# A change to a kernel

A Trainium2 kernel in raw Bass. Each change is traced through the code before it is run; then its result is given, and at the end why.

## The inputs

From the reference program:

~~~python
kernel_name = 'mk_flamingo_gated_d1_seqx_r8_09de60'
~~~

The reference program's inputs, by name, type and shape:

~~~text
x: float32 [8, 256, 256]
ctx_2048: float32 [8, 64, 256]
itok_Sx4_0_63: int32 [256, 4]
g_xattn: float32 [1]
g_ffn: float32 [1]
L0_xattn_desc_router: float32 [64, 256]
L0_xattn_W_q: float32 [256, 256]
L0_xattn_b_q: float32 [256]
L0_ffn_gate_W_packed: int32 [2048, 128]
L0_ffn_gate_scales: float32 [2048, 8]
L0_ffn_up_W_packed: int32 [2048, 128]
L0_ffn_up_scales: float32 [2048, 8]
L0_ffn_down_W_packed: int32 [256, 1024]
L0_ffn_down_scales: float32 [256, 64]
~~~

## The kernel

This version passes the check below.

~~~python
from contextlib import ExitStack
import concourse.bass as bass
from concourse import mybir
ALU = mybir.AluOpType
ACT = mybir.ActivationFunctionType
F32 = mybir.dt.float32
F32R = mybir.dt.float32r
F16 = mybir.dt.float16
I32 = mybir.dt.int32
U32 = mybir.dt.uint32
P = 128
LN_EPS = 1e-5
MASKED = -3.0e38
GELU_CUBIC = 0.044715
GELU_SCALE = 0.7978845608028654
FP4_MASK = 0x8E008E00 - (1 << 32)
FP4_SHIFT = 16384.0
def build_program(
    nc: bass.Bass,
    x: bass.AP,
    ctx_sets: bass.AP,
    token_sets: bass.AP,
    g_xattn: bass.AP,
    g_ffn: bass.AP,
    router: bass.AP,
    w_q: bass.AP,
    b_q: bass.AP,
    gate_packed: bass.AP,
    gate_scales: bass.AP,
    up_packed: bass.AP,
    up_scales: bass.AP,
    down_packed: bass.AP,
    down_scales: bass.AP,
    out: bass.AP,
):
    BATCH, SEQ, D = x.shape
    SETS = ctx_sets.shape[1]
    PICKS = token_sets.shape[1]
    MLP = gate_packed.shape[0]
    KT = D // P
    TILES = BATCH * SEQ // P
    CT = 4
    CHUNKS = TILES // CT
    TOK = CT * P
    HALVES = SEQ // P
    CB = CT // HALVES
    ST = HALVES * P
    UNITS = MLP // P
    CODES = 3 * D // 2
    WU = 3 * D
    BLK = 32
    SU = WU // BLK
    PG = 2
    PRING = 4
    RING = 2
    SCORE_SCALE = float(D) ** -0.5
    assert KT == 2 and HALVES == 2 and UNITS % RING == 0 and down_packed.shape[0] == D
    LEAD = 2
    DECODE_LEAD = 3
    LAG = 2
    STATS_1, CENTER_1, TURN_1, SCORE, WEIGH, TURN_PROBS, ATTEND, STATS_2, CENTER_2, TURN_2 = 0, 1, 2, 3, 4, 5, 6, 7, 8, 9
    SEQ_BEGIN = (0, 5)
    AT_OUT = (12, 15)
    x_v = x.rearrange("b (h p) d -> p (b h) d", p=P)
    out_v = out.rearrange("b (h p) d -> p (b h) d", p=P)
    ctx_v = ctx_sets.rearrange("b n d -> n b d")
    with ExitStack() as stack:
        def sb(name, shape, dt=F32):
            return stack.enter_context(nc.sbuf_tensor(name, shape, dt))
        def psum(name, shape):
            return stack.enter_context(nc.psum_tensor(name, shape, F32))
        def sem(name):
            return stack.enter_context(nc.semaphore(name))
        x_sb = sb("x_sb", [P, TILES, D])
        ctx_sb = sb("ctx_sb", [SETS, BATCH, D])
        tok_sb = sb("tok_sb", [P, HALVES, PICKS], I32)
        tok_f = sb("tok_f", [P, HALVES, PICKS])
        router_sb = sb("router_sb", [SETS, D])
        bq_sb = sb("bq_sb", [P, KT])
        router_t = sb("router_t", [P, KT, SETS])
        score_w = sb("score_w", [P, KT, SETS])
        iota_i = sb("iota_i", [P, SETS], I32)
        iota_f = sb("iota_f", [P, SETS])
        allowed = sb("allowed", [P, HALVES, SETS])
        score_bias = sb("score_bias", [P, HALVES, SETS])
        gates_in = sb("gates_in", [P, 2])
        gates = sb("gates", [P, 2])
        half_gate = sb("half_gate", [P, 2])
        ident = sb("ident", [P, P])
        minus_half = sb("minus_half", [P, HALVES])
        stats = sb("stats", [P, CB, HALVES, 6])
        mean_var = sb("mean_var", [P, CB, HALVES, 2])
        var_eps = sb("var_eps", [P, CB, HALVES])
        rstd = sb("rstd", [P, CB, HALVES])
        shift = sb("shift", [P, CB, HALVES])
        normed = sb("normed", [P, CB, HALVES, D])
        ln1_t = sb("ln1_t", [P, CB, KT, ST])
        scores = sb("scores", [P, CB, HALVES, SETS])
        top8 = sb("top8", [P, CB, HALVES, 8])
        top8_at = sb("top8_at", [P, CB, HALVES, 8], U32)
        top2_at = sb("top2_at", [P, CB, HALVES, 2])
        lead = sb("lead", [P, CB, HALVES])
        lead_tanh = sb("lead_tanh", [P, CB, HALVES])
        w_first = sb("w_first", [P, CB, HALVES])
        w_second = sb("w_second", [P, CB, HALVES])
        probs_a = sb("probs_a", [P, HALVES, SETS])
        probs_b = sb("probs_b", [P, HALVES, SETS])
        probs = sb("probs", [P, CB, HALVES, SETS])
        probs_t = sb("probs_t", [SETS, CB, ST])
        out_t = sb("out_t", [P, KT, TOK])
        packed = sb("packed", [P, PRING, CODES], I32)
        scales_sb = sb("scales_sb", [P, UNITS, SU])
        high_codes = sb("high_codes", [P, CODES], I32)
        code_bits = sb("code_bits", [P, CODES], I32)
        w_nat = sb("w_nat", [P, 2, WU])
        w_hi = sb("w_hi", [P, UNITS, WU], F32R)
        w_lo = sb("w_lo", [P, UNITS, WU], F32R)
        xt_hi = sb("xt_hi", [P, CHUNKS, KT, TOK], F32R)
        xt_lo = sb("xt_lo", [P, CHUNKS, KT, TOK], F32R)
        act = sb("act", [P, RING, TOK])
        half_gu = sb("half_gu", [P, 2, TOK])
        wq_sb = half_gu[:, 0, :].rearrange("p (k d) -> p k d", k=KT)
        bq_wide = half_gu[:, 1, 0:KT * P].rearrange("p (k e) -> p k e", k=KT)
        act_hi = sb("act_hi", [P, RING, TOK], F32R)
        act_lo = sb("act_lo", [P, 2, TOK], F32R)
        gate_ps = psum("gate_ps", [P, 2, TOK])
        up_ps = psum("up_ps", [P, 2, TOK])
        acc_ps = psum("acc_ps", [P, KT, TOK])
        misc_ps = psum("misc_ps", [P, 2, TOK])
        x_loaded = [sem(f"x_loaded{b}") for b in range(CB)]
        x_rest_loaded = sem("x_rest_loaded")
        ctx_loaded = sem("ctx_loaded")
        ctx_rest_loaded = sem("ctx_rest_loaded")
        router_loaded = sem("router_loaded")
        small_loaded = sem("small_loaded")
        wq_loaded = sem("wq_loaded")
        scales_loaded = sem("scales_loaded")
        packed_loaded = [sem(f"packed_loaded{g}") for g in range(UNITS // PG)]
        stored = sem("stored")
        ident_made = sem("ident_made")
        iota_made = sem("iota_made")
        minus_half_made = sem("minus_half_made")
        setup = sem("setup")
        bq_spread = sem("bq_spread")
        router_turned = sem("router_turned")
        router_copied = sem("router_copied")
        score_w_done = sem("score_w_done")
        score_w_copied = sem("score_w_copied")
        gates_ready = sem("gates_ready")
        lined_up = sem("lined_up")
        unpacked = sem("unpacked")
        scaled = sem("scaled")
        unit_turned = sem("unit_turned")
        hi_stored = sem("hi_stored")
        lo_stored = sem("lo_stored")
        attn = sem("attn")
        var_ready = sem("var_ready")
        rstd_ready = sem("rstd_ready")
        shift_ready = sem("shift_ready")
        normed_ready = sem("normed_ready")
        ln1_turned = sem("ln1_turned")
        ln1_copied = sem("ln1_copied")
        scores_done = sem("scores_done")
        scores_read = sem("scores_read")
        lead_ready = sem("lead_ready")
        lead_tanh_ready = sem("lead_tanh_ready")
        probs_ready = sem("probs_ready")
        probs_turned = sem("probs_turned")
        probs_copied = sem("probs_copied")
        attended = sem("attended")
        x_updated = sem("x_updated")
        ln2_turned = sem("ln2_turned")
        xt_hi_ready = sem("xt_hi_ready")
        xt_lo_ready = sem("xt_lo_ready")
        gate_done = sem("gate_done")
        up_done = sem("up_done")
        squared = sem("squared")
        cubic_done = sem("cubic_done")
        tanh_done = sem("tanh_done")
        halved = sem("halved")
        gated_up = sem("gated_up")
        inter_done = sem("inter_done")
        inter_hi = sem("inter_hi")
        inter_lo = sem("inter_lo")
        down_done = sem("down_done")
        acc_copied = sem("acc_copied")
        out_turned = sem("out_turned")
        out_ready = sem("out_ready")
        def turned_unit(u):
            return (gate_ps, up_ps, misc_ps)[min(u, LEAD)]
        def next_sequences(c, n, stage):
            return [(c + 1) * CB + i for i in range(CB) if c + 1 < CHUNKS and n == SEQ_BEGIN[i] + stage]
        LN_COUNT = {(0, 0): 1, (1, 0): 2, (0, 1): 3, (1, 1): 4}
        for c in range(CHUNKS):
            for n in range(UNITS):
                for ln, stage in ((0, STATS_1), (1, STATS_2)):
                    for b in next_sequences(c, n, stage):
                        LN_COUNT[b, ln] = len(LN_COUNT) + 1
        block = stack.enter_context(nc.Block())
        @block.sync
        def _(sp):
            def load_x(b0, b1, done):
                t = slice(b0 * HALVES, b1 * HALVES)
                sp.dma_start(x_sb[:, t, :], x_v[:, t, :]).then_inc(done, 16)
            def load_packed(g):
                at = g * PG % PRING
                ring = slice(at, at + PG)
                units = slice(g * PG * P, (g + 1) * PG * P)
                if g * PG >= PRING:
                    sp.wait_ge(unpacked, (g + 1) * PG - PRING)
                for m, src in ((0, gate_packed), (1, up_packed)):
                    sp.dma_start(packed[:, ring, m * P:(m + 1) * P],
                                 src[units, :].rearrange("(u p) j -> p u j", p=P)).then_inc(packed_loaded[g], 16)
                half = P // 2
                for a in range(KT):
                    sp.dma_start(packed[:, ring, 2 * P + a * half:2 * P + (a + 1) * half],
                                 down_packed[a * P:(a + 1) * P, g * PG * half:(g + 1) * PG * half]
                                 .rearrange("p (u j) -> p u j", u=PG)).then_inc(packed_loaded[g], 16)
            load_x(0, 1, x_loaded[0])
            load_x(1, 2, x_loaded[1])
            sp.dma_start(router_sb[:, :], router).then_inc(router_loaded, 16)
            sp.dma_start(tok_sb[:, :, :], token_sets.rearrange("(h p) k -> p h k", p=P)).then_inc(small_loaded, 16)
            sp.dma_start(wq_sb[:, :, :], w_q.rearrange("(k p) d -> p k d", p=P)).then_inc(wq_loaded, 16)
            sp.dma_start(bq_sb[:, :], b_q.rearrange("(k p) -> p k", p=P),
                         allow_slow_non_contiguous=True).then_inc(small_loaded, 16)
            for i, g in enumerate((g_xattn, g_ffn)):
                sp.dma_start(gates_in[:, i:i + 1],
                             g.rearrange("(a b) -> a b", a=1).to_broadcast([P, 1])).then_inc(small_loaded, 16)
            load_packed(0)
            for m, src in ((0, gate_scales), (1, up_scales)):
                sp.dma_start(scales_sb[:, :, m * D // BLK:(m + 1) * D // BLK],
                             src.rearrange("(u p) b -> p u b", p=P)).then_inc(scales_loaded, 16)
            q = P // BLK
            for a in range(KT):
                at = 2 * D // BLK + a * q
                sp.dma_start(scales_sb[:, :, at:at + q],
                             down_scales[a * P:(a + 1) * P, :].rearrange("p (u b) -> p u b", b=q)).then_inc(scales_loaded, 16)
            sp.dma_start(ctx_sb[:, 0:CB, :], ctx_v[:, 0:CB, :]).then_inc(ctx_loaded, 16)
            load_packed(1)
            load_x(CB, BATCH, x_rest_loaded)
            sp.dma_start(ctx_sb[:, CB:BATCH, :], ctx_v[:, CB:BATCH, :]).then_inc(ctx_rest_loaded, 16)
            for g in range(PRING // PG, UNITS // PG):
                load_packed(g)
            for b in range(2 * CHUNKS):
                sp.wait_ge(out_ready, b + 1)
                t = slice(b * HALVES, (b + 1) * HALVES)
                sp.dma_start(out_v[:, t, :], x_sb[:, t, :]).then_inc(stored, 16)
            sp.wait_ge(stored, 16 * 2 * CHUNKS)
        @block.gpsimd
        def _(pool):
            pool.memset(ident[:, :], 0.0).then_inc(ident_made, 1)
            pool.iota(iota_i[:, :], [[1, SETS]], base=0, channel_multiplier=0).then_inc(iota_made, 1)
            pool.wait_ge(ident_made, 1)
            pool.affine_select(out=ident[:, :], in_=ident[:, :], compare_op=ALU.not_equal, fill=1.0, base=0,
                               pattern=[[-1, P]], channel_multiplier=1).then_inc(ident_made, 1)
            pool.memset(minus_half[:, :], -0.5).then_inc(minus_half_made, 1)
            def scale_unit(u):
                if u == 0:
                    pool.wait_ge(scales_loaded, 16 * 4)
                pool.wait_ge(unpacked, u + 1)
                if u >= 2:
                    pool.wait_ge(unit_turned, u - 1)
                codes = code_bits[:, :].bitcast(F16).rearrange("p (b k) -> p b k", k=BLK)
                w = w_nat[:, u % 2, :].rearrange("p (b k) -> p b k", k=BLK)
                s = scales_sb[:, u, :].unsqueeze(2).to_broadcast([P, SU, BLK])
                pool.tensor_tensor(w, codes, s, ALU.mult).then_inc(scaled, 1)
            def root(b, ln):
                pool.wait_ge(var_ready, LN_COUNT[b, ln])
                if (b, ln) == (0, 0):
                    pool.wait_ge(minus_half_made, 1)
                if b >= CB or ln > 0:
                    pool.wait_ge(normed_ready, LN_COUNT[(b, 0) if ln else (b - CB, 1)])
                pool.tensor_tensor(rstd[:, b % CB, :], var_eps[:, b % CB, :], minus_half[:, :],
                                   ALU.pow).then_inc(rstd_ready, 1)
            def low_part(s):
                pool.wait_ge(inter_hi, s + 1)
                if s >= 2:
                    pool.wait_ge(down_done, s - 1)
                pool.tensor_tensor(act_lo[:, s % 2, :], act[:, s % RING, :],
                                   act_hi[:, s % RING, :].bitcast(F32), ALU.subtract).then_inc(inter_lo, 1)
            root(0, 0)
            root(1, 0)
            scale_unit(0)
            scale_unit(1)
            root(0, 1)
            root(1, 1)
            scale_unit(2)
            for c in range(CHUNKS):
                for n in range(UNITS):
                    if c * UNITS + n >= 1:
                        low_part(c * UNITS + n - 1)
                    if c == 0 and n + DECODE_LEAD < UNITS:
                        scale_unit(n + DECODE_LEAD)
                    for b in next_sequences(c, n, STATS_1):
                        root(b, 0)
                    for b in next_sequences(c, n, STATS_2):
                        root(b, 1)
            low_part(CHUNKS * UNITS - 1)
        @block.scalar
        def _(sc):
            sc.wait_ge(router_turned, 1)
            sc.activation(router_t[:, :, :], acc_ps[:, 0, 0:KT * SETS].rearrange("p (k n) -> p k n", k=KT),
                          ACT.Copy).then_inc(router_copied, 1)
            sc.wait_ge(small_loaded, 16 * 4)
            sc.activation(gates[:, :], gates_in[:, :], ACT.Tanh).then_inc(gates_ready, 1)
            sc.wait_ge(score_w_done, 1)
            sc.activation(score_w[:, :, :], acc_ps[:, 1, 0:KT * SETS].rearrange("p (k n) -> p k n", k=KT),
                          ACT.Copy).then_inc(score_w_copied, 1)
            def unit_high(u):
                sc.wait_ge(unit_turned, u + 1)
                for b in range(2):
                    sc.activation(w_hi[:, u, b * WU // 2:(b + 1) * WU // 2], turned_unit(u)[:, b, 0:WU // 2],
                                  ACT.Copy, scale=FP4_SHIFT).then_inc(hi_stored, 1)
            def normalise(b, ln):
                sc.wait_ge(shift_ready, LN_COUNT[b, ln])
                if b >= CB or ln > 0:
                    if ln > 0:
                        sc.wait_ge(ln1_turned, b + 1)
                    else:
                        sc.wait_ge(ln2_turned, b - CB + 1)
                for h in range(HALVES):
                    i = sc.activation(normed[:, b % CB, h, :], x_sb[:, b * HALVES + h, :], ACT.Identity,
                                      bias=shift[:, b % CB, h:h + 1], scale=rstd[:, b % CB, h:h + 1])
                i.then_inc(normed_ready, 1)
            def half(b):
                return misc_ps[:, b % CB, :].rearrange("p (k t) -> p k t", k=KT)
            def ln1_out(b):
                sc.wait_ge(ln1_turned, b + 1)
                sc.activation(ln1_t[:, b % CB, :, :], half(b), ACT.Copy).then_inc(ln1_copied, 1)
            def lead_out(b):
                sc.wait_ge(lead_ready, b + 1)
                sc.activation(lead_tanh[:, b % CB, :], lead[:, b % CB, :], ACT.Tanh, scale=0.5).then_inc(lead_tanh_ready, 1)
            def probs_out(b):
                sc.wait_ge(probs_turned, b + 1)
                sc.activation(probs_t[:, b % CB, :], misc_ps[0:SETS, b % CB, 0:ST], ACT.Copy).then_inc(probs_copied, 1)
            def ln2_high(b):
                sc.wait_ge(ln2_turned, b + 1)
                at = b % CB * ST
                sc.activation(xt_hi[:, b // CB, :, at:at + ST], half(b), ACT.Copy).then_inc(xt_hi_ready, 1)
            def acc_out(c):
                sc.wait_ge(down_done, UNITS * (c + 1))
                if c > 0:
                    sc.wait_ge(out_turned, CB * c)
                for a in range(KT):
                    sc.activation(out_t[:, a, :], acc_ps[:, a, :], ACT.Copy, scale=gates[:, 1:2]).then_inc(acc_copied, 1)
            def square(s):
                sc.wait_ge(gate_done, s + 1)
                if s >= RING:
                    sc.wait_ge(inter_lo, s - RING + 1)
                sc.activation(act[:, s % RING, :], gate_ps[:, s % 2, :], ACT.Square).then_inc(squared, 1)
                if s >= 2:
                    sc.wait_ge(inter_done, s - 1)
                sc.activation(half_gu[:, s % 2, :], gate_ps[:, s % 2, :], ACT.Copy, scale=0.5).then_inc(halved, 1)
            def tanh(s):
                sc.wait_ge(cubic_done, s + 1)
                sc.activation(act[:, s % RING, :], act[:, s % RING, :], ACT.Tanh,
                              scale=2.0 * GELU_SCALE * GELU_CUBIC).then_inc(tanh_done, 1)
            def high_part(s):
                sc.wait_ge(inter_done, s + 1)
                if s >= RING:
                    sc.wait_ge(down_done, s - RING + 1)
                sc.activation(act_hi[:, s % RING, :], act[:, s % RING, :], ACT.Copy).then_inc(inter_hi, 1)
            for b in range(CB):
                normalise(b, 0)
            for b in range(CB):
                ln1_out(b)
            unit_high(0)
            for b in range(CB):
                lead_out(b)
            for b in range(CB):
                probs_out(b)
            unit_high(1)
            for b in range(CB):
                normalise(b, 1)
            for b in range(CB):
                ln2_high(b)
            for c in range(CHUNKS):
                for n in range(UNITS):
                    s = c * UNITS + n
                    square(s)
                    if s >= 1:
                        high_part(s - 1)
                    if c == 0 and LEAD <= n + 1 < UNITS:
                        unit_high(n + 1)
                    tanh(s)
                    if c > 0 and n == LAG - 1:
                        acc_out(c - 1)
                    for b in next_sequences(c, n, CENTER_1):
                        normalise(b, 0)
                    for b in next_sequences(c, n, TURN_1):
                        ln1_out(b)
                    for b in next_sequences(c, n, WEIGH - 1):
                        lead_out(b)
                    for b in next_sequences(c, n, TURN_PROBS):
                        probs_out(b)
                    for b in next_sequences(c, n, CENTER_2):
                        normalise(b, 1)
                    for b in next_sequences(c, n, TURN_2):
                        ln2_high(b)
            high_part(CHUNKS * UNITS - 1)
            acc_out(CHUNKS - 1)
        @block.vector
        def _(dve):
            chain = [0]
            def link(ins):
                chain[0] += 1
                ins.then_inc(attn, 1)
                dve.wait_ge(attn, chain[0])
            def layer_stats(b, ln):
                q = b % CB
                if ln > 0:
                    dve.wait_ge(x_updated, b + 1)
                elif b < CB:
                    dve.wait_ge(x_loaded[b], 16)
                elif b == CB:
                    dve.wait_ge(x_rest_loaded, 16)
                for h in range(HALVES):
                    i = dve.bn_stats(stats[:, q, h, :], x_sb[:, b * HALVES + h, :])
                link(i)
                for h in range(HALVES):
                    i = dve.bn_aggr(mean_var[:, q, h, :], stats[:, q, h, :])
                link(i)
                dve.tensor_scalar(var_eps[:, q, :], mean_var[:, q, :, 1], LN_EPS, None, ALU.add).then_inc(var_ready, 1)
            def center(b, ln):
                q = b % CB
                dve.wait_ge(rstd_ready, LN_COUNT[b, ln])
                dve.scalar_tensor_tensor(shift[:, q, :], mean_var[:, q, :, 0], -1.0, rstd[:, q, :],
                                         ALU.mult, ALU.mult).then_inc(shift_ready, 1)
            def pick(b):
                q = b % CB
                dve.wait_ge(scores_done, b + 1)
                dve.scalar_tensor_tensor(
                    scores[:, q, :, :].rearrange("p h n -> p (h n)"), misc_ps[:, q, 0:HALVES * SETS], SCORE_SCALE,
                    score_bias[:, :, :].rearrange("p h n -> p (h n)"), ALU.mult, ALU.add).then_inc(scores_read, 1)
                dve.wait_ge(scores_read, b + 1)
                for h in range(HALVES):
                    i = dve.max(top8[:, q, h, :], scores[:, q, h, :])
                link(i)
                dve.tensor_tensor(lead[:, q, :], top8[:, q, :, 0], top8[:, q, :, 1], ALU.subtract).then_inc(lead_ready, 1)
                for h in range(HALVES):
                    i = dve.max_index(top8_at[:, q, h, :], top8[:, q, h, :], scores[:, q, h, :])
                link(i)
                dve.tensor_copy(top2_at[:, q, :, :], top8_at[:, q, :, 0:2]).then_inc(attn, 1)
                chain[0] += 1
            def weigh(b):
                q = b % CB
                dve.wait_ge(lead_tanh_ready, b + 1)
                dve.tensor_scalar(w_first[:, q, :], lead_tanh[:, q, :], 1.0, half_gate[:, 0:1], ALU.add, ALU.mult)
                link(dve.tensor_scalar(w_second[:, q, :], lead_tanh[:, q, :], half_gate[:, 1:2], half_gate[:, 0:1],
                                       ALU.mult, ALU.add))
                for h in range(HALVES):
                    dve.tensor_scalar(probs_a[:, h, :], iota_f[:, :], top2_at[:, q, h, 0:1], w_first[:, q, h:h + 1],
                                      ALU.is_equal, ALU.mult)
                    i = dve.tensor_scalar(probs_b[:, h, :], iota_f[:, :], top2_at[:, q, h, 1:2],
                                          w_second[:, q, h:h + 1], ALU.is_equal, ALU.mult)
                link(i)
                dve.tensor_tensor(probs[:, q, :, :], probs_a[:, :, :], probs_b[:, :, :], ALU.add).then_inc(probs_ready, 1)
            def tiles(b):
                return x_sb[:, b * HALVES:(b + 1) * HALVES, :].rearrange("p t d -> p (t d)")
            def add_attention(b):
                dve.wait_ge(attended, b + 1)
                dve.tensor_tensor(tiles(b), misc_ps[:, b % CB, :], tiles(b), ALU.add).then_inc(x_updated, 1)
            def ln2_low(b):
                dve.wait_ge(xt_hi_ready, b + 1)
                at = b % CB * ST
                dve.tensor_tensor(xt_lo[:, b // CB, :, at:at + ST],
                                  misc_ps[:, b % CB, :].rearrange("p (k t) -> p k t", k=KT),
                                  xt_hi[:, b // CB, :, at:at + ST].bitcast(F32), ALU.subtract).then_inc(xt_lo_ready, 1)
            def add_output(b):
                dve.wait_ge(out_turned, b + 1)
                dve.tensor_tensor(tiles(b), misc_ps[:, b % CB, :], tiles(b), ALU.add).then_inc(out_ready, 1)
            def unpack(u, stage):
                words = packed[:, u % PRING, :]
                if stage == 0:
                    if u % PG == 0:
                        dve.wait_ge(packed_loaded[u // PG], 16 * 4)
                    dve.tensor_scalar(high_codes[:, :], words, 0xF0, 12, ALU.bitwise_and,
                                      ALU.logical_shift_left).then_inc(lined_up, 1)
                    return
                dve.wait_ge(lined_up, 3 * u + stage)
                if stage == 1:
                    dve.scalar_tensor_tensor(words, words, 0xF, high_codes[:, :], ALU.bitwise_and,
                                             ALU.bitwise_or).then_inc(lined_up, 1)
                elif stage == 2:
                    dve.scalar_tensor_tensor(words, words, 3, words, ALU.logical_shift_left,
                                             ALU.bitwise_or).then_inc(lined_up, 1)
                else:
                    if u > 0:
                        dve.wait_ge(scaled, u)
                    dve.tensor_scalar(code_bits[:, :], words, 9, FP4_MASK, ALU.logical_shift_left,
                                      ALU.bitwise_and).then_inc(unpacked, 1)
            def unit_low(u):
                dve.wait_ge(hi_stored, 2 * (u + 1))
                for b in range(2):
                    part = slice(b * WU // 2, (b + 1) * WU // 2)
                    dve.scalar_tensor_tensor(w_lo[:, u, part], turned_unit(u)[:, b, 0:WU // 2], FP4_SHIFT,
                                             w_hi[:, u, part].bitcast(F32), ALU.mult,
                                             ALU.subtract).then_inc(lo_stored, 1)
            def cubic(s):
                dve.wait_ge(halved, s + 1)
                a = act[:, s % RING, :]
                dve.scalar_tensor_tensor(a, a, 1.0 / GELU_CUBIC, half_gu[:, s % 2, :], ALU.add,
                                         ALU.mult).then_inc(cubic_done, 1)
            def gate_up(s):
                dve.wait_ge(up_done, s + 1)
                dve.wait_ge(cubic_done, s + 1)
                h = half_gu[:, s % 2, :]
                dve.tensor_tensor(h, up_ps[:, s % 2, :], h, ALU.mult).then_inc(gated_up, 1)
            def combine(s):
                dve.wait_ge(tanh_done, s + 1)
                dve.wait_ge(gated_up, s + 1)
                a = act[:, s % RING, :]
                dve.scalar_tensor_tensor(a, a, 1.0, half_gu[:, s % 2, :], ALU.add, ALU.mult).then_inc(inter_done, 1)
            step = [0]
            def setup_link(ins):
                step[0] += 1
                ins.then_inc(setup, 1)
                dve.wait_ge(setup, step[0])
            for b in range(CB):
                layer_stats(b, 0)
            dve.wait_ge(small_loaded, 16 * 4)
            dve.tensor_copy(bq_wide[:, :, :], bq_sb[:, :].unsqueeze(2).to_broadcast([P, KT, P])).then_inc(bq_spread, 1)
            center(0, 0)
            center(1, 0)
            setup_link(dve.tensor_copy(tok_f[:, :, :], tok_sb[:, :, :]))
            dve.wait_ge(iota_made, 1)
            setup_link(dve.tensor_copy(iota_f[:, :], iota_i[:, :]))
            for k in range(PICKS):
                for h in range(HALVES):
                    pick_k = tok_f[:, h, k:k + 1]
                    if k == 0:
                        i = dve.tensor_scalar(allowed[:, h, :], iota_f[:, :], pick_k, None, ALU.is_equal)
                    else:
                        i = dve.scalar_tensor_tensor(allowed[:, h, :], iota_f[:, :], pick_k, allowed[:, h, :],
                                                     ALU.is_equal, ALU.add)
                if k < 3:
                    i.then_inc(setup, 1)
                    step[0] += 1
                    unpack(0, k)
                    dve.wait_ge(setup, step[0])
                else:
                    setup_link(i)
            setup_link(dve.tensor_scalar(allowed[:, :, :], allowed[:, :, :], 0.5, MASKED, ALU.is_lt, ALU.mult))
            unpack(0, 3)
            dve.wait_ge(gates_ready, 1)
            for i, sign in enumerate((0.5, -0.5)):
                dve.tensor_scalar(half_gate[:, i:i + 1], gates[:, 0:1], sign, None, ALU.mult)
            dve.wait_ge(score_w_copied, 1)
            cb = acc_ps[:, 1, KT * SETS:(KT + 1) * SETS].unsqueeze(1).to_broadcast([P, HALVES, SETS])
            setup_link(dve.scalar_tensor_tensor(score_bias[:, :, :], cb, SCORE_SCALE, allowed[:, :, :],
                                                ALU.mult, ALU.add))
            pick(0)
            pick(1)
            weigh(0)
            weigh(1)
            for stage in range(4):
                unpack(1, stage)
            add_attention(0)
            layer_stats(0, 1)
            add_attention(1)
            layer_stats(1, 1)
            unit_low(0)
            center(0, 1)
            center(1, 1)
            unit_low(1)
            ln2_low(0)
            ln2_low(1)
            for stage in range(4):
                unpack(2, stage)
            for c in range(CHUNKS):
                for n in range(UNITS):
                    s = c * UNITS + n
                    ahead = n + DECODE_LEAD if c == 0 and n + DECODE_LEAD < UNITS else None
                    cubic(s)
                    if ahead:
                        unpack(ahead, 0)
                    if c == 0 and LEAD <= n + 1 < UNITS:
                        unit_low(n + 1)
                    if ahead:
                        unpack(ahead, 1)
                    gate_up(s)
                    if ahead:
                        unpack(ahead, 2)
                    combine(s)
                    if ahead:
                        unpack(ahead, 3)
                    for b in next_sequences(c, n, SCORE):
                        pick(b)
                    for b in next_sequences(c, n, ATTEND):
                        add_attention(b)
                    for b in next_sequences(c, n, TURN_2):
                        ln2_low(b)
                    if c > 0 and n in AT_OUT:
                        add_output((c - 1) * CB + AT_OUT.index(n))
                    for b in next_sequences(c, n, STATS_1):
                        layer_stats(b, 0)
                    for b in next_sequences(c, n, CENTER_1):
                        center(b, 0)
                    for b in next_sequences(c, n, WEIGH):
                        weigh(b)
                    for b in next_sequences(c, n, STATS_2):
                        layer_stats(b, 1)
                    for b in next_sequences(c, n, CENTER_2):
                        center(b, 1)
            for b in range((CHUNKS - 1) * CB, BATCH):
                add_output(b)
        @block.tensor
        def _(pe):
            def turn_router():
                pe.wait_ge(ident_made, 2)
                pe.wait_ge(router_loaded, 16)
                for k in range(KT):
                    i = pe.transpose(acc_ps[:, 0, k * SETS:(k + 1) * SETS], router_sb[:, k * P:(k + 1) * P],
                                     ident[0:SETS, 0:SETS])
                i.then_inc(router_turned, 1)
            def fold_router():
                pe.wait_ge(router_copied, 1)
                pe.wait_ge(wq_loaded, 16)
                for k in range(KT):
                    for e in range(KT):
                        pe.matmul(acc_ps[:, 1, k * SETS:(k + 1) * SETS], wq_sb[:, e, k * P:(k + 1) * P],
                                  router_t[:, e, :], start=(e == 0), stop=(e == KT - 1))
                pe.wait_ge(bq_spread, 1)
                for e in range(KT):
                    i = pe.matmul(acc_ps[:, 1, KT * SETS:(KT + 1) * SETS], bq_wide[:, e, :], router_t[:, e, :],
                                  start=(e == 0), stop=(e == KT - 1))
                i.then_inc(score_w_done, 1)
            def turn_normed(b, ln, done):
                pe.wait_ge(normed_ready, LN_COUNT[b, ln])
                for k in range(KT):
                    for h in range(HALVES):
                        at = k * ST + h * P
                        i = pe.transpose(misc_ps[:, b % CB, at:at + P], normed[:, b % CB, h, k * P:(k + 1) * P], ident[:, :])
                i.then_inc(done, 1)
            def score(b):
                pe.wait_ge(ln1_copied, b + 1)
                if b == 0:
                    pe.wait_ge(score_w_copied, 1)
                for h in range(HALVES):
                    for k in range(KT):
                        i = pe.matmul(misc_ps[:, b % CB, h * SETS:(h + 1) * SETS], ln1_t[:, b % CB, k, h * P:(h + 1) * P],
                                      score_w[:, k, :], start=(k == 0), stop=(k == KT - 1))
                i.then_inc(scores_done, 1)
            def turn_probs(b):
                pe.wait_ge(probs_ready, b + 1)
                for h in range(HALVES):
                    i = pe.transpose(misc_ps[0:SETS, b % CB, h * P:(h + 1) * P], probs[:, b % CB, h, :], ident[:, :])
                i.then_inc(probs_turned, 1)
            def attend(b):
                pe.wait_ge(probs_copied, b + 1)
                if b == 0:
                    pe.wait_ge(ctx_loaded, 16)
                if b == CB:
                    pe.wait_ge(ctx_rest_loaded, 16)
                for h in range(HALVES):
                    i = pe.matmul(misc_ps[:, b % CB, h * D:(h + 1) * D], probs_t[:, b % CB, h * P:(h + 1) * P],
                                  ctx_sb[:, b, :], start=True, stop=True)
                i.then_inc(attended, 1)
            def turn_unit(u):
                pe.wait_ge(scaled, u + 1)
                for i6 in range(WU // P):
                    b, at = divmod(i6 * P, WU // 2)
                    i = pe.transpose(turned_unit(u)[:, b, at:at + P], w_nat[:, u % 2, i6 * P:(i6 + 1) * P], ident[:, :])
                i.then_inc(unit_turned, 1)
            def unit_copied(u):
                pe.wait_ge(hi_stored, 2 * (u + 1))
                pe.wait_ge(lo_stored, 2 * (u + 1))
            def project(c, n, m, into, done):
                first, last = True, (KT - 1, 2)
                for k in range(KT):
                    w = slice(m * D + k * P, m * D + (k + 1) * P)
                    for j, (wt, xt) in enumerate(((w_hi, xt_hi), (w_hi, xt_lo), (w_lo, xt_hi))):
                        i = pe.matmul(into, wt[:, n, w], xt[:, c, k, :], start=first, stop=(k, j) == last)
                        first = False
                i.then_inc(done, 1)
            def down(s):
                c, n = divmod(s, UNITS)
                pe.wait_ge(inter_hi, s + 1)
                if n == 0 and c > 0:
                    pe.wait_ge(acc_copied, KT * c)
                for part in range(3):
                    if part == 2:
                        pe.wait_ge(inter_lo, s + 1)
                    for a in range(KT):
                        wt = w_lo if part == 1 else w_hi
                        h = act_lo[:, s % 2, :] if part == 2 else act_hi[:, s % RING, :]
                        i = pe.matmul(acc_ps[:, a, :], wt[:, n, 2 * D + a * P:2 * D + (a + 1) * P], h,
                                      start=(n == 0 and part == 0), stop=(n == UNITS - 1 and part == 2))
                i.then_inc(down_done, 1)
            def turn_output(b):
                pe.wait_ge(acc_copied, KT * (b // CB + 1))
                if b >= CB:
                    pe.wait_ge(out_ready, b - CB + 1)
                for h in range(HALVES):
                    for a in range(KT):
                        at = h * D + a * P
                        t = (b % CB * HALVES + h) * P
                        i = pe.transpose(misc_ps[:, b % CB, at:at + P], out_t[:, a, t:t + P], ident[:, :])
                i.then_inc(out_turned, 1)
            turn_router()
            fold_router()
            for b in range(CB):
                turn_normed(b, 0, ln1_turned)
            for b in range(CB):
                score(b)
            turn_unit(0)
            for b in range(CB):
                turn_probs(b)
            for b in range(CB):
                attend(b)
            turn_unit(1)
            for b in range(CB):
                turn_normed(b, 1, ln2_turned)
            for c in range(CHUNKS):
                pe.wait_ge(xt_lo_ready, CB * (c + 1))
                for n in range(UNITS):
                    s = c * UNITS + n
                    if c == 0:
                        unit_copied(n)
                    if s >= 2:
                        pe.wait_ge(halved, s - 1)
                    project(c, n, 0, gate_ps[:, n % 2, :], gate_done)
                    if s == 0:
                        unit_copied(1)
                    if s >= 2:
                        pe.wait_ge(gated_up, s - 1)
                    project(c, n, 1, up_ps[:, n % 2, :], up_done)
                    left = None
                    for stage, run, done in (
                        (TURN_1, lambda b: turn_normed(b, 0, ln1_turned), ln1_copied),
                        (SCORE, score, scores_read),
                        (TURN_PROBS, turn_probs, probs_copied),
                        (ATTEND, attend, x_updated),
                        (TURN_2, lambda b: turn_normed(b, 1, ln2_turned), xt_lo_ready),
                    ):
                        for b in next_sequences(c, n, stage):
                            if c == 0:
                                unit_copied(min(n + LEAD - 1, UNITS - 1))
                            elif stage == TURN_1:
                                pe.wait_ge(out_ready, CB * (c - 1))
                            run(b)
                            left = (done, b + 1)
                    if c > 0 and n in AT_OUT:
                        b = (c - 1) * CB + AT_OUT.index(n)
                        if c + 1 < CHUNKS:
                            pe.wait_ge(xt_lo_ready, b + 2 * CB + 1)
                        turn_output(b)
                    if s >= LAG:
                        down(s - LAG)
                    if c == 0 and n + LEAD < UNITS:
                        unit_copied(n + LEAD - 1)
                        if left:
                            pe.wait_ge(*left)
                        turn_unit(n + LEAD)
            for s in range(CHUNKS * UNITS - LAG, CHUNKS * UNITS):
                down(s)
            for b in range((CHUNKS - 1) * CB, BATCH):
                turn_output(b)
_INS = ["x", "ctx_2048", "itok_Sx4_0_63", "g_xattn", "g_ffn", "L0_xattn_desc_router", "L0_xattn_W_q", "L0_xattn_b_q",
        "L0_ffn_gate_W_packed", "L0_ffn_gate_scales", "L0_ffn_up_W_packed", "L0_ffn_up_scales",
        "L0_ffn_down_W_packed", "L0_ffn_down_scales"]
_OUTS = [((8, 256, 256), "float32")]
def kernel(**inputs):
    import numpy as _np
    import concourse.bacc as _bacc
    from concourse import mybir as _mybir
    from concourse.bass_utils import run_bass_kernel_spmd as _run
    nc = _bacc.Bacc("TRN2", target_bir_lowering=False, num_devices=1)
    arrays, args = {}, []
    for name in _INS:
        a = _np.ascontiguousarray(inputs[name])
        arrays[f"in_{name}_dram"] = a
        args.append(nc.dram_tensor(f"in_{name}_dram", a.shape, _mybir.dt.from_np(a.dtype), kind="ExternalInput").ap())
    for i, (shape, dtype) in enumerate(_OUTS):
        dt = _mybir.dt.from_np(_np.dtype(dtype))
        args.append(nc.dram_tensor(f"out_{i}_dram", shape, dt, kind="ExternalOutput").ap())
    build_program(nc, *args)
    r = _run(nc, [arrays], core_ids=[0])
    got = tuple(r.results[0][f"out_{i}_dram"] for i in range(len(_OUTS)))
    return got[0]
~~~

## The check

Each version is built for the chip and then run in the instruction-level simulator with its race detector on. The run must end, and the outputs must be finite and agree with the reference within bounds. A version can fail by a data race, a semaphore race, a deadlock, NaN or inf, wrong values, a read of memory that it has not written, or a refusal by the build. The simulator fills memory that was never written with NaN and refuses most reads of bytes that still belong to an earlier tile. The race detector takes semaphore waits and drains, with what follows from them, as order. Queue order serves between TensorE's matmuls and transposes, except in the row-tile case below; on another engine it does not order a compute instruction's write after an earlier compute instruction's read, whatever the distance. It also counts as data races, when nothing orders them, two engines on one PSUM bank and 32-partition quadrant, reads included; two matmuls from different row tiles of one tiling mode into one bank and quadrant; and two Pool instructions in which different Q7 cores both read or both write the same 16 partitions, the cores being counted from each operand's start partition. A wait on an engine's compute instruction covers its earlier compute instructions. Most reads of SBUF or PSUM bytes last written under another tensor's name are refused, padding included.

## Change 1, to the kernel above

~~~diff
--- before.py
+++ after.py
@@ -8,12 +8,15 @@
 F16 = mybir.dt.float16
 I32 = mybir.dt.int32
 U32 = mybir.dt.uint32
+U8 = mybir.dt.uint8
+F8E5 = mybir.dt.float8e5
 P = 128
 LN_EPS = 1e-5
 MASKED = -3.0e38
 GELU_CUBIC = 0.044715
 GELU_SCALE = 0.7978845608028654
-FP4_MASK = 0x8E008E00 - (1 << 32)
+LOW_NIBBLES = 0x0F0F0F0F
+CODE_BITS = 0x8E8E8E8E - (1 << 32)
 FP4_SHIFT = 16384.0
 def build_program(
     nc: bass.Bass,
@@ -110,8 +113,9 @@
         out_t = sb("out_t", [P, KT, TOK])
         packed = sb("packed", [P, PRING, CODES], I32)
         scales_sb = sb("scales_sb", [P, UNITS, SU])
-        high_codes = sb("high_codes", [P, CODES], I32)
-        code_bits = sb("code_bits", [P, CODES], I32)
+        code_bytes = sb("code_bytes", [P, 2, CODES // 4], I32)
+        nibbles = sb("nibbles", [P, WU // P, 2, P // 8], I32)
+        code_bits = sb("code_bits", [P, 2, WU // 4], I32)
         w_nat = sb("w_nat", [P, 2, WU])
         w_hi = sb("w_hi", [P, UNITS, WU], F32R)
         w_lo = sb("w_lo", [P, UNITS, WU], F32R)
@@ -147,6 +151,7 @@
         score_w_done = sem("score_w_done")
         score_w_copied = sem("score_w_copied")
         gates_ready = sem("gates_ready")
+        compacted = sem("compacted")
         lined_up = sem("lined_up")
         unpacked = sem("unpacked")
         scaled = sem("scaled")
@@ -207,7 +212,7 @@
                 ring = slice(at, at + PG)
                 units = slice(g * PG * P, (g + 1) * PG * P)
                 if g * PG >= PRING:
-                    sp.wait_ge(unpacked, (g + 1) * PG - PRING)
+                    sp.wait_ge(compacted, (g + 1) * PG - PRING)
                 for m, src in ((0, gate_packed), (1, up_packed)):
                     sp.dma_start(packed[:, ring, m * P:(m + 1) * P],
                                  src[units, :].rearrange("(u p) j -> p u j", p=P)).then_inc(packed_loaded[g], 16)
@@ -260,10 +265,13 @@
                 pool.wait_ge(unpacked, u + 1)
                 if u >= 2:
                     pool.wait_ge(unit_turned, u - 1)
-                codes = code_bits[:, :].bitcast(F16).rearrange("p (b k) -> p b k", k=BLK)
-                w = w_nat[:, u % 2, :].rearrange("p (b k) -> p b k", k=BLK)
-                s = scales_sb[:, u, :].unsqueeze(2).to_broadcast([P, SU, BLK])
-                pool.tensor_tensor(w, codes, s, ALU.mult).then_inc(scaled, 1)
+                q = P // BLK
+                codes = code_bits[:, u % 2, :].bitcast(F8E5).rearrange("p (g i b k) -> p g i b k", i=2, b=q, k=BLK // 2)
+                w = w_nat[:, u % 2, :].rearrange("p (g i b k) -> p g i b k", i=2, b=q, k=BLK // 2)
+                s = (scales_sb[:, u, :].rearrange("p (g b) -> p g b", b=q).unsqueeze(3)
+                     .to_broadcast([P, WU // P, q, BLK // 2]))
+                for i in range(2):
+                    pool.tensor_tensor(w[:, :, i], codes[:, :, i], s, ALU.mult).then_inc(scaled, 1)
             def root(b, ln):
                 pool.wait_ge(var_ready, LN_COUNT[b, ln])
                 if (b, ln) == (0, 0):
@@ -306,6 +314,14 @@
             sc.wait_ge(score_w_done, 1)
             sc.activation(score_w[:, :, :], acc_ps[:, 1, 0:KT * SETS].rearrange("p (k n) -> p k n", k=KT),
                           ACT.Copy).then_inc(score_w_copied, 1)
+            def compact(u):
+                if u % PG == 0:
+                    sc.wait_ge(packed_loaded[u // PG], 16 * 4)
+                if u >= 2:
+                    sc.wait_ge(unpacked, u - 1)
+                sc.activation(code_bytes[:, u % 2, :].bitcast(U8),
+                              packed[:, u % PRING, :].bitcast(U8).rearrange("p (j b) -> p j b", b=4)[:, :, 0],
+                              ACT.Copy).then_inc(compacted, 1)
             def unit_high(u):
                 sc.wait_ge(unit_turned, u + 1)
                 for b in range(2):
@@ -319,7 +335,11 @@
                     else:
                         sc.wait_ge(ln2_turned, b - CB + 1)
                 for h in range(HALVES):
-                    i = sc.activation(normed[:, b % CB, h, :], x_sb[:, b * HALVES + h, :], ACT.Identity,
+                    into, src = normed[:, b % CB, h, :], x_sb[:, b * HALVES + h, :]
+                    if ln > 0:
+                        into = into.rearrange("p (k i j) -> p k i j", k=KT, i=2)
+                        src = src.rearrange("p (k j i) -> p k i j", k=KT, i=2)
+                    i = sc.activation(into, src, ACT.Identity,
                                       bias=shift[:, b % CB, h:h + 1], scale=rstd[:, b % CB, h:h + 1])
                 i.then_inc(normed_ready, 1)
             def half(b):
@@ -364,11 +384,14 @@
                 normalise(b, 0)
             for b in range(CB):
                 ln1_out(b)
+            compact(0)
             unit_high(0)
+            compact(1)
             for b in range(CB):
                 lead_out(b)
             for b in range(CB):
                 probs_out(b)
+            compact(2)
             unit_high(1)
             for b in range(CB):
                 normalise(b, 1)
@@ -377,11 +400,13 @@
             for c in range(CHUNKS):
                 for n in range(UNITS):
                     s = c * UNITS + n
+                    if c == 0 and LEAD <= n + 1 < UNITS:
+                        unit_high(n + 1)
                     square(s)
                     if s >= 1:
                         high_part(s - 1)
-                    if c == 0 and LEAD <= n + 1 < UNITS:
-                        unit_high(n + 1)
+                    if c == 0 and n + DECODE_LEAD < UNITS:
+                        compact(n + DECODE_LEAD)
                     tanh(s)
                     if c > 0 and n == LAG - 1:
                         acc_out(c - 1)
@@ -470,25 +495,25 @@
                 dve.wait_ge(out_turned, b + 1)
                 dve.tensor_tensor(tiles(b), misc_ps[:, b % CB, :], tiles(b), ALU.add).then_inc(out_ready, 1)
             def unpack(u, stage):
-                words = packed[:, u % PRING, :]
+                both = nibbles[:, :, :, :].rearrange("p g i j -> p (g i j)")
+                words = code_bytes[:, u % 2, :].rearrange("p (g j) -> p g j", g=WU // P)
                 if stage == 0:
-                    if u % PG == 0:
-                        dve.wait_ge(packed_loaded[u // PG], 16 * 4)
-                    dve.tensor_scalar(high_codes[:, :], words, 0xF0, 12, ALU.bitwise_and,
-                                      ALU.logical_shift_left).then_inc(lined_up, 1)
-                    return
-                dve.wait_ge(lined_up, 3 * u + stage)
-                if stage == 1:
-                    dve.scalar_tensor_tensor(words, words, 0xF, high_codes[:, :], ALU.bitwise_and,
-                                             ALU.bitwise_or).then_inc(lined_up, 1)
-                elif stage == 2:
-                    dve.scalar_tensor_tensor(words, words, 3, words, ALU.logical_shift_left,
+                    dve.wait_ge(compacted, u + 1)
+                    if u > 0:
+                        dve.wait_ge(unpacked, u)
+                    dve.tensor_scalar(nibbles[:, :, 0, :], words, LOW_NIBBLES, None, ALU.bitwise_and)
+                    dve.tensor_scalar(nibbles[:, :, 1, :], words, 4, LOW_NIBBLES,
+                                      ALU.logical_shift_right, ALU.bitwise_and).then_inc(lined_up, 1)
+                elif stage == 1:
+                    dve.wait_ge(lined_up, 2 * u + 1)
+                    dve.scalar_tensor_tensor(both, both, 3, both, ALU.logical_shift_left,
                                              ALU.bitwise_or).then_inc(lined_up, 1)
                 else:
-                    if u > 0:
-                        dve.wait_ge(scaled, u)
-                    dve.tensor_scalar(code_bits[:, :], words, 9, FP4_MASK, ALU.logical_shift_left,
-                                      ALU.bitwise_and).then_inc(unpacked, 1)
+                    dve.wait_ge(lined_up, 2 * u + 2)
+                    if u >= 2:
+                        dve.wait_ge(scaled, 2 * (u - 1))
+                    dve.tensor_scalar(code_bits[:, u % 2, :], both, 1, CODE_BITS,
+                                      ALU.logical_shift_left, ALU.bitwise_and).then_inc(unpacked, 1)
             def unit_low(u):
                 dve.wait_ge(hi_stored, 2 * (u + 1))
                 for b in range(2):
@@ -533,15 +558,10 @@
                     else:
                         i = dve.scalar_tensor_tensor(allowed[:, h, :], iota_f[:, :], pick_k, allowed[:, h, :],
                                                      ALU.is_equal, ALU.add)
-                if k < 3:
-                    i.then_inc(setup, 1)
-                    step[0] += 1
-                    unpack(0, k)
-                    dve.wait_ge(setup, step[0])
-                else:
-                    setup_link(i)
+                setup_link(i)
             setup_link(dve.tensor_scalar(allowed[:, :, :], allowed[:, :, :], 0.5, MASKED, ALU.is_lt, ALU.mult))
-            unpack(0, 3)
+            for stage in range(3):
+                unpack(0, stage)
             dve.wait_ge(gates_ready, 1)
             for i, sign in enumerate((0.5, -0.5)):
                 dve.tensor_scalar(half_gate[:, i:i + 1], gates[:, 0:1], sign, None, ALU.mult)
@@ -553,7 +573,7 @@
             pick(1)
             weigh(0)
             weigh(1)
-            for stage in range(4):
+            for stage in range(3):
                 unpack(1, stage)
             add_attention(0)
             layer_stats(0, 1)
@@ -565,25 +585,23 @@
             unit_low(1)
             ln2_low(0)
             ln2_low(1)
-            for stage in range(4):
+            for stage in range(3):
                 unpack(2, stage)
             for c in range(CHUNKS):
                 for n in range(UNITS):
                     s = c * UNITS + n
                     ahead = n + DECODE_LEAD if c == 0 and n + DECODE_LEAD < UNITS else None
-                    cubic(s)
                     if ahead:
                         unpack(ahead, 0)
                     if c == 0 and LEAD <= n + 1 < UNITS:
                         unit_low(n + 1)
                     if ahead:
                         unpack(ahead, 1)
+                    cubic(s)
                     gate_up(s)
                     if ahead:
                         unpack(ahead, 2)
                     combine(s)
-                    if ahead:
-                        unpack(ahead, 3)
                     for b in next_sequences(c, n, SCORE):
                         pick(b)
                     for b in next_sequences(c, n, ATTEND):
@@ -657,10 +675,13 @@
                                   ctx_sb[:, b, :], start=True, stop=True)
                 i.then_inc(attended, 1)
             def turn_unit(u):
-                pe.wait_ge(scaled, u + 1)
+                pe.wait_ge(scaled, 2 * (u + 1))
                 for i6 in range(WU // P):
                     b, at = divmod(i6 * P, WU // 2)
-                    i = pe.transpose(turned_unit(u)[:, b, at:at + P], w_nat[:, u % 2, i6 * P:(i6 + 1) * P], ident[:, :])
+                    into = turned_unit(u)[:, b, at:at + P]
+                    if i6 < 2 * KT:
+                        into = into.rearrange("p (i j) -> p j i", i=2)
+                    i = pe.transpose(into, w_nat[:, u % 2, i6 * P:(i6 + 1) * P], ident[:, :])
                 i.then_inc(unit_turned, 1)
             def unit_copied(u):
                 pe.wait_ge(hi_stored, 2 * (u + 1))
~~~

### Trace

1. Hunks, in order.
 - Constants: `U8`, `F8E5`, `LOW_NIBBLES`, `CODE_BITS` replace `FP4_MASK`.
 - Buffers: `code_bytes`, `nibbles` and a two-slot `code_bits` replace `high_codes` and the one-slot `code_bits`. New semaphore `compacted`.
 - SP: the `packed` ring waits on `compacted`.
 - Pool: `scale_unit` reads fp8 and issues two instructions, so `scaled` rises by 2 per unit.
 - ScalarE: new `compact`, a permuted `normalise` for `ln > 0`, `unit_high` moved before `square`.
 - VectorE: `unpack` has three stages, prologue calls change, `cubic` moves later.
 - PE: `turn_unit` waits on twice the count and writes a permuted output for `i6 < 4`.

2. Space. Removed: 384·4 + 384·4 = 3072 bytes per partition. Added: 2·96·4 + 6·2·16·4 + 2·192·4 = 768 + 768 + 1536 = 3072. There is no growth.

3. Shapes. CODES = 384 and WU = 768. `compact` reads 1536 bytes as (384, 4) and keeps byte 0, giving 384 bytes into 96 words. `words` is [P, 6, 16], matching `nibbles[:, :, i, :]`. `both` is [P, 192], matching a `code_bits` slot. As fp8, a slot has 768 elements, (g i b k) = 6·2·4·16. All agree.

4. Is the decode right? For nibble n3n2n1n0, `n | n<<3` is at most 0x7F and stays in its byte; shifting by 1 gives at most 0xFE. Mask 0x8E keeps bit 7 = n3, bits 3 and 2 = n2 n1, bit 1 = n0. In e5m2 that is sign, the two low exponent bits and the top mantissa bit. Bias 15 against 1 gives 2^-14, and `FP4_SHIFT` restores it; e = 0, m = 1 gives 0.5·2^-14, also right. Copying a byte through fp32 is exact for 0..255.

5. Do the new masks survive as immediates? 0x0F0F0F0F needs more than 24 bits, so an fp32 path would spoil it. The Trainium skill's page on DVE scalar operands says that in bit-vector mode an immediate is a raw 32-bit pattern and logical operations are exact on the 32-bit lane. `CODE_BITS` is written signed, like the old mask. This closes on that statement.

6. Does the nibble order remain consistent? The byte j of group g holds elements 2j and 2j+1; now i=0 holds the evens, i=1 the odds, at position i·64+j. A 32-element scale block is 16 bytes, so block b covers k = 0..15 in both halves; `s` broadcasts (g, b) over 16. Correct.
 For gate and up, w_nat columns become contraction partitions after the transpose: position i·64+j is element 2j+i. `normalise` with `ln > 0` writes `(k i j)` from `(k j i)`, so LN2 columns have the same order, and so do `xt_hi` and `xt_lo`.
 For down, the contraction is over MLP rows in the permuted order. `into.rearrange("p (i j) -> p j i", i=2)` sends gate or up row t = 2j+i to column i·64+j, so activation partitions match. Groups 4 and 5 (down) keep plain output columns, the D rows of the result. LN1 keeps plain order for the router fold. Values agree.

7. Is the permuted PSUM output legal? It is fp32, within one bank, partitions in dim 0, steps 1 and 64 inside 128 columns. The PSUM page's warning on stepped transpose outputs concerns 1- and 2-byte elements. Element count 64·2 = 128 matches the identity's columns. Whether the builder demands a two-dimensional output is in no printed line; this stays as a residual risk.

8. Other operands. Pool `tensor_tensor`: outputs and codes [P, 6, 4, 16], scales with a zero last step; three free dimensions, SBUF only, mixed dtypes as with fp16 before. Both instructions start at partition 0, so each Q7 core stays on its own partitions and the halves are disjoint. ScalarE `normalise` also has three free dimensions. The byte view of `packed` is under its own name, written by DMA.

9. Semaphores. `lined_up`: stage 0 brings it to 2u+1, stage 1 to 2u+2; waits read 2u+1 and 2u+2. For u=0: 1, 2; u=5: 11, 12; u=15: 31, 32. The first stage-0 write carries no increment, but the second follows it on VectorE and the wait covers earlier ones. `scaled` ≥ 2(u+1) needs both Pool instructions of unit u.

10. Buffer reuse.
 - `nibbles`: stage 0 waits `unpacked` ≥ u, so the previous stage 2 has read it.
 - `code_bytes[u % 2]`: `compact(u)` waits `unpacked` ≥ u-1, covering stage 0 of u-2; for u=2 this is 1.
 - `code_bits[u % 2]`: stage 2 waits `scaled` ≥ 2(u-1), covering both reads of u-2.
 - `w_nat`: the `unit_turned` wait stays.
 - `packed`: g=2 waits `compacted` ≥ 2, so slots 0 and 1 have been read; odd units rely on the even unit's DMA wait before them on ScalarE.

11. Prologue deadlock? `unpack(0, 0)` needs `compact(0)`, behind both `ln1_out`. Those need `center`, `bq_spread` and the router fold, all issued before on VectorE or not dependent on unpacking. `unit_high(0)` needs `scale_unit(0)`, after `unpack(0)`, and PE's `score`, already fed by `ln1_out`. `compact(1)` precedes `lead_out`, but waits only on the DMA. `compact(2)` waits `unpacked` ≥ 1. `unit_high(1)` needs `unpack(1)` after `weigh`, which `lead_out` feeds. It moves.

12. Loop deadlock? At n=0: `square(0)`, `compact(3)` (needs `unpacked` ≥ 2), VectorE `unpack(3, 0)`, `cubic(0)`, then `tanh(0)`. At n=1, `unit_high(2)` first needs `turn_unit(2)`, at the end of PE iteration 0. At n=5, `unit_high(6)` needs PE iteration 4; `square(5)` needs the gate projection of iteration 5; `compact(8)` follows `high_part(4)`, whose `combine(4)` is already in VectorE iteration 4. Then `unpack(8, 0)`, `unit_low(6)`, `cubic(5)`, `gate_up(5)`. PE iteration 5 waits on `unit_low(6)` before its sequence stage, after both projections are issued. In the last decode trips `ahead` is None while `unit_high` and `unit_low` continue. No step needs a later one.

13. The move of `unit_high` before `square`: could ScalarE and VectorE collide on `misc_ps`? PE waits `left` before a `turn_unit` whose trip ran a sequence stage, and PE's sequence stages fall on separate n for the two sequences. `unit_low` waits `hi_stored`, and PE waits `unit_copied` before reuse. `cubic`'s operands remain guarded by `halved`, `gate_up` by `cubic_done`.

14. Weighing. No race, miscount, cycle or unwritten read was found. The riskiest accesses are the stepped transpose output, closed for values by step 6, and `compact`'s reuse of `code_bytes`, closed by `sc.wait_ge(unpacked, u - 1)`. The remaining doubt is a builder refusal of an operand's form. The forecast is a pass.

Verdict before the run: it passes the check (chance of passing: 80 in 100).

### Result

The version passed the check.

## Why change 1 passed

A near version failed with a data race:

~~~text
RaceCondition: Single-core race (core 0)
WRITE(nibbles) without proper synchronization with prior op READ(nibbles) which is DVE instruction #87, but this WRITE is only synchronized with DVE instructions through #86.
Prior Instruction I-1446 : DVE TensorScalarPtr wait:S[scaled]>=2 out=[dt.int32@code_bits_set:[[384, 128], [1, 192]]] in=[dt.int32@nibbles_set:[[192, 128], [1, 192]], 1, -1903260018] op0=AluOpType.logical_shift_left reverse0=False op1=AluOpType.bitwise_and reverse1=False apply_transpose=False is_tensor_scalar_addr=False is_scalar_tensor_tensor=False is_tensor_tensor_scan=False negate_second_output=False  update:S[unpacked]++1
[cut]
~~~

From that version to this one:

~~~diff
--- before.py
+++ after.py
@@ -500,4 +500,6 @@
                 if stage == 0:
                     dve.wait_ge(compacted, u + 1)
+                    if u > 0:
+                        dve.wait_ge(unpacked, u)
                     dve.tensor_scalar(nibbles[:, :, 0, :], words, LOW_NIBBLES, None, ALU.bitwise_and)
                     dve.tensor_scalar(nibbles[:, :, 1, :], words, 4, LOW_NIBBLES,
~~~

The likeliest place to break was the single `nibbles` buffer, because `code_bytes` and `code_bits` have two slots and `nibbles` has one. Stage 0 of unit u overwrites what stage 2 of unit u-1 still reads. `dve.wait_ge(unpacked, u)` keeps it right, because stage 2 carries `.then_inc(unpacked, 1)`. The check's text gives the rule: outside TensorE, queue order does not order a compute instruction's write after an earlier compute instruction's read.

The near version lacked exactly that wait. Its message names I-1446, the read of `nibbles` with `wait:S[scaled]>=2`. Since the code waits `2 * (u - 1)`, that is stage 2 of u = 2. The write is therefore most likely stage 0 of `unpack(3, 0)`, which follows it directly as the loop begins. The wait `compacted` >= 4 does not help: `compact(3)` itself waits only for `unpacked` >= 2, one unit short. The order reached #86, which fits the stage 1 that stage 2's own `lined_up` wait covered; the read was #87. With the line, unit 3 waits for `unpacked` >= 3.

Earlier units had other VectorE waits in between, such as the `link` waits in `pick` and `layer_stats`. That fits the report naming u = 2.

The trace in hindsight. The forecast was right. Step 10 decided it: "stage 0 waits `unpacked` ≥ u, so the previous stage 2 has read it" is the line whose absence broke the near version. Step 14 did not rank it among the riskiest accesses.

Step 11 is false where it says `compact(1)` "waits only on the DMA". With u = 1, neither `u % PG == 0` nor `u >= 2` holds, so it has no wait of its own; it relies on `compact(0)`'s wait, as step 10 says. The absence of a cycle there is unaffected.

The pass settles step 7's doubt for this builder: the stepped transpose output was accepted and gave values within the bounds. It also bears out the decode and ordering of steps 4 to 6 in the simulator. A run on a chip is not run.

To carry over. When a decode pipeline gives some of its scratch buffers two slots, check the one left single for a wait on its last reader, even on the same VectorE queue. A wait on an upstream stage may cover only an earlier unit, as `compacted` does here.
